# A change to a kernel

A Trainium2 kernel in raw Bass. Each change is traced through the code before it is run; then its result is given, and at the end why.

## The inputs

From the reference program:

~~~python
kernel_name = 'mk_recurrent_d2_jaxref_r8_2ba5a2'
~~~

The reference program's inputs, by name, type and shape:

~~~text
L0_attn_x: float32 [2, 1024, 128]
L0_attn_Wq: float32 [128, 128]
L0_attn_bq: float32 [128]
L0_attn_Wk: float32 [128, 128]
L0_attn_bk: float32 [128]
L0_attn_Wv: float32 [128, 128]
L0_attn_bv: float32 [128]
L0_attn_Wp: float32 [128, 128]
L0_attn_bp: float32 [128]
L0_attn_bias_table: float32 [249, 16]
L0_attn_temperature: float32 [1]
L0_ffn_router_w: float32 [8, 128]
L0_ffn_expert_bias: float32 [8]
L0_ffn_w1: float32 [8, 256, 128]
L0_ffn_w3: float32 [8, 256, 128]
L0_ffn_w2: float32 [8, 128, 256]
L0_ffn_sw1: float32 [2, 256, 128]
L0_ffn_sw3: float32 [2, 256, 128]
L0_ffn_sw2: float32 [2, 128, 256]
L1_attn_W_Q: float32 [128, 128]
L1_attn_W_K: float32 [128, 128]
L1_attn_W_V: float32 [128, 128]
L1_attn_W_O: float32 [128, 128]
L1_ffn_ln1_w: float32 [128]
L1_ffn_ln1_b: float32 [128]
L1_ffn_ln2_w: float32 [128]
L1_ffn_ln2_b: float32 [128]
L1_ffn_smha_sim: float32 [128, 8]
L1_ffn_smha_gates: float32 [8]
L1_ffn_q_proj: float32 [8, 128, 128]
L1_ffn_k_proj: float32 [8, 128, 128]
L1_ffn_v_proj: float32 [8, 128, 128]
L1_ffn_o_proj: float32 [8, 128, 128]
L1_ffn_moe_sim: float32 [128, 8]
L1_ffn_moe_gates: float32 [8]
L1_ffn_w1: float32 [8, 128, 128]
L1_ffn_w2: float32 [8, 128, 128]
~~~

## The kernel

This version passes the check below. Parts that the changes do not touch are left out, as marked.

~~~python
import math
from contextlib import ExitStack
import concourse.bass as bass
from concourse import mybir
F32 = mybir.dt.float32
BF16 = mybir.dt.bfloat16
F32R = mybir.dt.float32r
ALU = mybir.AluOpType
ACT = mybir.ActivationFunctionType
AX = mybir.AxisListType
P = 128
C = 128
BATCH, SEQ = 2, 1024
TOK = BATCH * SEQ
NT = TOK // P
NC = TOK // 512
# ... lines 17 to 19 left out
GROUPS = BATCH * NG
KT = SEQ // P
PARTS = 3
PAIRS = HG // 2
HALVES = 2 * GROUPS
# ... lines 25 to 29 left out
EXP = 8
# ... lines 31 to 73 left out
        for n, what in enumerate(s_units(layer, H)):
# ... lines 75 to 85 left out
def s_plan(layer):
    stream, ends = s_stream(layer)
    marks = [min(stands_before(layer, H, ends), len(stream)) if H + 1 < HALVES else len(stream) for H in range(HALVES)]
    plan = []
    for H in range(HALVES):
        part = stream[marks[H]:marks[H + 1] if H + 1 < HALVES else len(stream)]
# ... lines 92 to 94 left out
        for what in part:
# ... lines 96 to 98 left out
            here[i].append(what)
            done += cost(what)
        if layer == 1 and H == COMB_HALF:
            here[2].append(("C",))
        plan.append(here)
    return stream[:marks[0]], plan
def ring_of(layer):
    first, plan = s_plan(layer)
    place, n = {}, 0
    for what in first + [w for H in plan for step in H for w in step]:
        if what[0] != "K":
            place[what] = n
# ... lines 111 to 120 stand in the diff
        if n == plan["hs"]:
            order.extend([("hs", 2 * b), ("hs", 2 * b + 1)])
        if n == plan["z"]:
            order.extend([("z", 2 * b), ("z", 2 * b + 1)])
# ... lines 125 to 136 stand in the diff
    ctx = ExitStack()
    with ctx:
        def sb(name, shape, dt=F32):
            return ctx.enter_context(nc.sbuf_tensor(name, shape, dt))
        def sem(name):
            return ctx.enter_context(nc.semaphore(name))
        def dram(name, shape, dt):
            return nc.dram_tensor(name, shape, dt).ap()
        q_dram = [dram(f"q_dram{l}", (GROUPS * HG, ROWS, SEQ), BF16) for l in range(2)]
        k_dram = [dram(f"k_dram{l}", (GROUPS * HG, TROWS, SEQ), BF16) for l in range(2)]
        sum_dram = [dram(f"sum_dram{l}", (HALVES, HG, 512), F32) for l in range(2)]
# ... lines 148 to 150 left out
        def bank(n, lo=0, hi=512):
            return PS[:, n * 512 + lo:n * 512 + hi]
        xT = sb("xT", [P, TOK])
        xnT = sb("xnT", [P, TOK])
        n1T = sb("n1T", [P, TOK])
        ident = sb("ident", [P, P])
# ... lines 157 to 174 left out
        small = sb("small", [P, 10, NT])
# ... lines 176 to 184 left out
        with ExitStack() as over:
# ... lines 186 to 194 left out
            w12_hi = part("w12_hi", 8)
# ... lines 196 to 200 left out
        fw = sb("fw", [P, 6 * 1024])
# ... lines 202 to 210 left out
        V = at(64, 8).rearrange("p (g k c) -> p g k c", g=GROUPS, k=KT)
        sT1 = at(64, 8)
        Vst = at(72, 8).rearrange("p (s k j c) -> p s k j c", s=2, k=KT, j=HG)
# ... lines 214 to 217 left out
        xtok = at(32, 8).rearrange("p (t c) -> p t c", t=NT)
        ztok = at(40, 8).rearrange("p (t c) -> p t c", t=NT)
        zz = at(132, 8).rearrange("p (t c) -> p t c", t=NT)
        lrow = at(140, 2)
        q32, k32 = at(80, 8), at(88, 8)
        qsp = bf(100, 12).rearrange("p (a t) -> p a t", a=PARTS)
# ... lines 224 to 232 stand in the diff
                    tmp[:, 512 + 64 * b:512 + 64 * b + 64].rearrange("p (e t) -> p e t", e=EXP)]
            return [tmp[:, k * 128:(k + 1) * 128].rearrange("p (t e) -> p t e", e=EXP) for k in range(4)] + [
                tmp[:, 512:640].rearrange("p (e t) -> p e t", e=EXP)]
        stats = gate_tmp[:, 640:736].rearrange("p (t n) -> p t n", t=NT)
        tblr = at(124, 5)[0:HEADS, 0:REL]
        dfull = at(124, 5)[0:HEADS, 256:256 + DREV]
        dpart = at(124, 5)[0:HEADS, 640:1216].bitcast(BF16).rearrange("h (a n) -> h a n", a=PARTS)
        cwb = at(100, 16).rearrange("p (s t) -> p s t", s=2)
        fw0 = fw[:, 0:1536].rearrange("p (s n) -> p s n", s=2)
        fa = fw[:, 2048:3072].rearrange("p (s n) -> p s n", s=2)
        fg = fw[:, 3072:5120].rearrange("p (s n) -> p s n", s=4)
        x_r = [x_hi, x_lo]
        g_r = [g_hi_lo[:, 2048 * h:2048 * (h + 1)].rearrange("p (s n) -> p s n", s=4) for h in range(2)]
# ... lines 246 to 252 stand in the diff
        Xe = [at(72, 4), at(76, 4)]
        Xe_r = [e_hi_lo[:, h * TOK:(h + 1) * TOK].rearrange("p (s t) -> p s t", s=2) for h in range(2)]
        P1 = [at(108, 4), at(128, 4)]
        vtok = [at(96, 4).rearrange("p (k c) -> p k c", k=KT), at(140, 4).rearrange("p (k c) -> p k c", k=KT)]
        qT, kT, vT = [at(100, 4), fw[:, 0:1024]], [at(104, 4), fw[:, 1024:2048]], [at(108, 4), fw[:, 2048:3072]]
        attnT = at(112, 8)
        hsT = at(120, 8)
        PT = [at(132, 8).rearrange("p (k q) -> p k q", k=KT // 2), at(80, 16).rearrange("p (k q) -> p k q", k=KT)]
        Xo = at(72, 8).rearrange("p (s t) -> p s t", s=4)
# ... lines 262 to 268 stand in the diff
        gg = at(72, 8).rearrange("p (s t) -> p s t", s=4)
        otok = at(72, 8).rearrange("p (t c) -> p t c", t=NT)
        bq, bk, bp = cols[:, 0:1], cols[:, 1:2], cols[:, 2:3]
        ln_w = [cols[:, 3:4], cols[:, 5:6]]
        ln_b = [cols[:, 4:5], cols[:, 6:7]]
        temp, qscale = cols[:, 7:8], cols[:, 8:9]
        x_in = [sem(f"x_in{c}") for c in range(NC)]
# ... lines 276 to 278 left out
        var_ready, rstd_ready = sem("var_ready"), sem("rstd_ready")
# ... lines 280 to 285 left out
        qk_stored = [[sem(f"qk_stored{l}{b}") for b in range(BATCH)] for l in range(2)]
# ... lines 287 to 303 left out
        rw_in = [sem(f"rw_in{e}") for e in range(EXP)]
        x_made, x_used, x_ev, vt_ps, vt_ev = (sem(n) for n in ("x_made", "x_used", "x_ev", "vt_ps", "vt_ev"))
        s1_ps, s1_max, s1_exp, s1_p, turn_full, o1_ps, o1_ev = (sem(n) for n in (
            "s1_ps", "s1_max", "s1_exp", "s1_p", "turn_full", "o1_ps", "o1_ev"))
        turn_free = [sem(f"turn_free{n}") for n in range(2)]
        ew_split, ehi_made, elo_made, n2hi_made, n2lo_made, mw_hi, mw_split = (sem(n) for n in (
            "ew_split", "ehi_made", "elo_made", "n2hi_made", "n2lo_made", "mw_hi", "mw_split"))
        ox_made, ox_used, hs_ev = sem("ox_made"), sem("ox_used"), sem("hs_ev")
# ... lines 312 to 330 left out
        def turn_bank(what, lo=0, hi=512):
            return bank(4 + TURN[what] % 2, lo, hi)
        def wait_turn(eng, what):
            eng.wait_ge(turn_full, TURN[what] + 1)
# ... lines 335 to 338 left out
        def chunk(n):
            return slice(512 * n, 512 * (n + 1))
        def ffn_experts(eng, expert, chain=None, per=0):
# ... lines 342 to 354 left out
        def _(sp):
# ... lines 356 to 381 left out
            def store_qk(l, b):
# ... lines 383 to 390 left out
                for row, parts in K_ROWS:
                    for n in range(parts):
                        dst = bass.AP(tensor=k_dram[l].tensor, offset=(b * HEADS * TROWS + (row + n) * HD) * SEQ,
                                      ap=[[TROWS * SEQ, HEADS], [SEQ, HD], [1, SEQ]])
                        sp.dma_start(dst, ksp[:, n, b * SEQ:(b + 1) * SEQ]).then_inc(qk_stored[l][b], 16)
# ... lines 396 to 488 left out
            sp.wait_ge(drev_stored, 16 * PARTS * BATCH)
# ... lines 490 to 505 left out
            def proj_weights(n, name):
                if n == 0:
                    sp.wait_ge(att[0]["r_done"], HALVES)
                    sp.wait_ge(y_ev, NC)
                sp.dma_start(fw[:, n * 1024:(n + 1) * 1024].rearrange("p (e c) -> p e c", e=EXP),
                             a["L1_ffn_" + name].rearrange("e c h -> c e h")).then_inc(fw_in, 16)
            rows = [comb_dram[n].rearrange("(e t) k -> e (t k)", e=EXP) for n in (1, 2)]
            def load_rw(n, *experts):
                for e in experts:
                    sp.dma_start(rwb[e], rows[n][e].partition_broadcast(P)).then_inc(rw_in[e], 16)
            def comb_out():
                sp.wait_ge(att[1]["ring_free"], place[1]["C",] + 1)
# ... lines 518 to 528 left out
            sp.wait_ge(att[1]["st_ps"], HG * steps_before(1, HALVES))
            load_rw(0, 6, 7)
            sp.wait_ge(fw_in, 16 * 4)
            sp.wait_ge(att[1]["r_done"], HALVES)
            proj_weights(4, "w1")
            proj_weights(5, "w2")
            for b in range(BATCH):
                wait_read(sp, ("comb", b))
# ... lines 537 to 539 left out
                sp.wait_ge(ox_made, 16 * (b + 1))
                rows_b = comb_dram[2].rearrange("(b e t) k -> b e (t k)", b=BATCH, e=EXP)[b]
                for e in range(EXP):
                    sp.dma_start(rwb[e][:, b * SEQ:(b + 1) * SEQ], rows_b[e].partition_broadcast(P)).then_inc(rw_in[e], 16)
# ... lines 544 to 547 left out
            sp.wait_ge(stored, 16 * NC)
        @block.gpsimd
        def _(pool):
# ... lines 551 to 578 left out
            def attention(l):
# ... lines 580 to 586 left out
                def max_parts(H):
# ... lines 588 to 600 left out
                    g.tensor_tensor(part[2], rest, part[1], ALU.subtract).then_inc(A["mp_ready"], 1)
                def normalise(H):
                    G, h = H // 2, H % 2
                    pool.wait_ge(A["rb_in"], 16 * (H + 1))
                    g.tensor_tensor(OT[:, G, 512 * h:512 * (h + 1)], Osb[:, h, :], RB[l][:, h, :], ALU.mult).then_inc(A["r_done"], 1)
# ... lines 606 to 618 left out
            def weights_split(n, half):
# ... lines 620 to 625 left out
                for k in (0, 256):
                    own.link(g.tensor_copy(hi[:, k:k + 256], w[:, k:k + 256]))
                    g.tensor_tensor(lo[:, k:k + 256], w[:, k:k + 256], hi[:, k:k + 256], ALU.subtract).then_inc(ew_split, 1)
# ... lines 629 to 633 left out
            for c in range(NC):
                part = slice(512 * c, 512 * (c + 1))
                pool.wait_ge(xhi_made, c + 1)
                g.tensor_tensor(x_r[1][:, part], xnT[:, part], x_r[0][:, part], ALU.subtract).then_inc(xlo_made, 1)
            def gate_units(n, n_term, base, slot, kind):
# ... lines 639 to 641 left out
                for u in range(8):
                    pool.wait_ge(g_made, n_term + base + u + 1)
                    g_ = fg[:, u % 4, :]
                    g.tensor_tensor(g_, g_, cwb[:, slot, 512 * (u // 2):512 * (u // 2 + 1)], ALU.mult).then_inc(gw_made, 1)
# ... lines 646 to 650 left out
            g.tensor_tensor(w_e_lo[4], w, w_e_hi[4], ALU.subtract).then_inc(mw_split, 1)
            for c in range(NC):
                pool.wait_ge(n2hi_made, c + 1)
                g.tensor_tensor(n2_r[1][:, chunk(c)], xnT[:, chunk(c)], n2_r[0][:, chunk(c)], ALU.subtract).then_inc(n2lo_made, 1)
        @block.scalar
        def _(act):
            s = nc.scalar
            def copies(first, dst, count_from):
                for c in range(NC):
                    act.wait_ge(tr_ps, count_from + c + 1)
                    s.activation(dst(c), bank(first + c), ACT.Copy).then_inc(tr_ev, 1)
            def split_hi(l, b):
                part = slice(b * SEQ, (b + 1) * SEQ)
                for n, (src, dst) in enumerate(((q32, qsp), (k32, ksp))):
                    act.wait_ge(q_ev if n == 0 else k_ev, 4 * l + 2 * b + 2)
                    s.activation(dst[:, 0, part], src[:, part], ACT.Copy).then_inc(hi_done, 1)
                for n, (src, dst) in enumerate(((q32, qsp), (k32, ksp))):
                    act.wait_ge(rest_done, 4 * l + 2 * b + n + 1)
                    s.activation(dst[:, 1, part], src[:, part], ACT.Copy).then_inc(mid_done, 1)
            def rows_out(n, b_rows):
                act.wait_ge(rows_ps, n + 1)
                s.activation(lrow, bank(b_rows), ACT.Copy).then_inc(rows_ev, 1)
# ... lines 673 to 676 left out
            def attention(l):
                A = att[l]
                def evac(H):
# ... lines 680 to 682 left out
                    s.activation(Osb[:, H % 2, :], bank(7), ACT.Copy).then_inc(A["o_ev"], 1)
# ... lines 684 to 699 left out
            def root_var(n):
                act.wait_ge(var_ready, n)
                s.activation(small[:, 2, :], small[:, 1, :], ACT.Sqrt).then_inc(rstd_ready, 1)
            def root_squares(n):
                act.wait_ge(ss_ready, n)
                s.activation(gl[:, n, 128:152], gl[:, n, 128:152], ACT.Sqrt).then_inc(norm_ready, 1)
# ... lines 706 to 717 left out
            s.activation(w_r[:, 0, 0, 0:512], fw0[:, 0, 0:512], ACT.Copy).then_inc(whi_made, 1)
            for c in range(NC):
                part = slice(512 * c, 512 * (c + 1))
                s.activation(x_r[0][:, part], xnT[:, part], ACT.Copy).then_inc(xhi_made, 1)
            gate_exps(1)
            act.wait_ge(late_in, 16 * LATE_LOADS)
            s.activation(gl[:, 0, 0:2 * EXP], erow[:, 1:3, :].rearrange("p a e -> p (a e)"), ACT.Exp, scale=-1.0).then_inc(gate_exp, 1)
            def silu_units(n, n_term, base, slot, kind):
                start = n_term + base
                for u in range(8):
# ... lines 728 to 731 left out
                    if u == 4 and not (isinstance(n, int) and n == FFN_SEQ - 1):
                        act.wait_ge(f_w[1 - slot], (start + 8 - (8 if slot == 0 else 0)) + 16)
                        s.activation(w_r[:, 1 - slot, 0, 0:512], fw0[:, 1 - slot, 0:512], ACT.Copy).then_inc(whi_made, 1)
            act.wait_ge(cb_ev, 1)
            for b in range(BATCH):
# ... lines 737 to 739 left out
            for c in range(NC):
                s.activation(n1T[:, 512 * c:512 * (c + 1)], bank(4 + c), ACT.Silu).then_inc(y_ev, 1)
# ... lines 742 to 745 left out
            for b in range(BATCH):
                for c in (2 * b, 2 * b + 1):
                    act.wait_ge(k_ps, 4 + c + 1)
                    s.activation(k32[:, 512 * c:512 * (c + 1)], bank(4 + c), ACT.Copy).then_inc(k_ev, 1)
                split_hi(1, b)
            root_var(3)
            for c in range(NC):
                act.wait_ge(tr_ps, 16 + c + 1)
                s.activation(n1T[:, 512 * c:512 * (c + 1)], bank(4 + c), ACT.Identity, bias=ln_b[0], scale=ln_w[0]).then_inc(tr_ev, 1)
            act.wait_ge(tr_ev, 20)
            s.activation(zz.rearrange("p t c -> p (t c)"), n1T[:, :], ACT.Square).then_inc(sq_ready, 1)
            rows_out(1, 4)
            root_squares(1)
            attention(1)
            def projected(c):
                act.wait_ge(att[1]["pj_ps"], c + 1)
# ... lines 762 to 767 stand in the diff
                    if e >= 2:
                        act.wait_ge(x_used, b * EXP + e - 1)
                    s.activation(Xe_r[0][:, e % 2, :], Xe[e % 2], ACT.Copy).then_inc(ehi_made, 1)
# ... lines 771 to 795 stand in the diff
                        s.activation(xnT[:, chunk(c)], turn_bank(("z", c)), ACT.Identity, bias=ln_b[1], scale=ln_w[1])\
                            .then_inc(read_sem(("z", c)), 1)
# ... lines 798 to 803 stand in the diff
                if n == plan["rows"]:
                    wait_turn(act, ("rows", b))
                    s.activation(lrow2[b], turn_bank(("rows", b)), ACT.Copy).then_inc(read_sem(("rows", b)), 1)
# ... lines 807 to 815 stand in the diff
                    if i >= 2:
                        wait_turn(act, ("P", i - 2, int((i - 2) % KT >= 4)))
                    w = (qt + 1) * P
                    s.activation(P1[i % 2][:, 0:w], PS[:, 1024 * (i % 2):1024 * (i % 2) + w], ACT.Exp,
                                 bias=small[:, 4, i:i + 1], accum_out=small[:, 5, i:i + 1]).then_inc(s1_exp, 1)
                if 2 <= i < TILES + 2:
                    q, qt = i - 2, (i - 2) % KT
                    b, half = q // KT, qt // 4
                    if b == 1:
                        act.wait_ge(o1_ps, half + 1)
                    for part in range(1 + half):
                        k0, k1 = 4 * part, min(qt + 1, 4 * part + 4)
                        what = ("P", q, part)
# ... lines 829 to 850 stand in the diff
            for c in range(NC):
                act.wait_ge(fin_ps, c + 1)
                s.activation(otok[:, 4 * c:4 * c + 4, :].rearrange("p t c -> p (t c)"), bank(c), ACT.Copy).then_inc(fin_ev, 1)
        @block.vector
        def _(dve):
            own = Chain(dve, dve_own)
            v = nc.vector
            mean, var, rs, dd = small[:, 0, :], small[:, 1, :], small[:, 2, :], small[:, 3, :]
            def layer_norm(n, src, dst, ready=None):
                for t in range(NT):
                    if ready and t % 4 == 0:
                        ready(t // 4)
                    ins = v.bn_stats(stats[:, t, :], src[:, t, :])
                own.link(ins)
                own.link(v.tensor_tensor(dd, stats[:, :, 1], stats[:, :, 4], ALU.add))
                own.link(v.tensor_scalar(mean, dd, 0.5, None, ALU.mult))
                own.link(v.tensor_tensor(dd, stats[:, :, 1], stats[:, :, 4], ALU.subtract))
                own.link(v.scalar_tensor_tensor(dd, dd, 0.25, dd, ALU.mult, ALU.mult))
                own.link(v.tensor_tensor(var, stats[:, :, 2], stats[:, :, 5], ALU.add))
                own.link(v.scalar_tensor_tensor(var, var, 1.0 / C, dd, ALU.mult, ALU.add))
                v.tensor_scalar(var, var, LN_EPS, None, ALU.add).then_inc(var_ready, 1)
                dve.wait_ge(rstd_ready, n)
                own.link(v.reciprocal(rs, rs))
                for t in range(NT):
                    ins = v.tensor_scalar(dst[:, t, :], src[:, t, :], mean[:, t:t + 1], rs[:, t:t + 1], ALU.subtract, ALU.mult)
                    if t % 4 == 3:
                        ins.then_inc(z_ready, 1)
            def split_rest(l, b):
                part = slice(b * SEQ, (b + 1) * SEQ)
                for n, (src, dst) in enumerate(((q32, qsp), (k32, ksp))):
                    dve.wait_ge(hi_done, 4 * l + 2 * b + n + 1)
                    v.tensor_tensor(src[:, part], src[:, part], dst[:, 0, part], ALU.subtract).then_inc(rest_done, 1)
                for n, (src, dst) in enumerate(((q32, qsp), (k32, ksp))):
                    dve.wait_ge(mid_done, 4 * l + 2 * b + n + 1)
                    v.tensor_tensor(dst[:, 2, part], src[:, part], dst[:, 1, part], ALU.subtract).then_inc(split_done, 1)
# ... lines 886 to 909 left out
            def gate_shift(n):
# ... lines 911 to 921 left out
                v.tensor_tensor(gated[:, :, :], src[:, :, :], per_token(small[:, 7, tokens(n)], n), ALU.subtract).then_inc(gx_ready, 1)
            def gate_weights(n):
                _, top2, _, gated, comb = gate_bufs(n)
# ... lines 925 to 930 left out
                v.tensor_tensor(comb[:, :, :].rearrange("p e t -> p t e"), gated[:, :, :], per_token(small[:, 9, tokens(n)], n),
                                ALU.mult).then_inc(comb_ready, 1)
# ... lines 933 to 935 left out
            def gate(n):
# ... lines 937 to 948 left out
            def gate_logits(n):
# ... lines 950 to 954 left out
                own.link(v.tensor_tensor(lg[:, :, :], raw, per_token(gl[:, n, 128:144], n), ALU.mult))
                own.link(v.tensor_tensor(lg[:, :, :], lg[:, :, :], per_expert(gl[:, n, 144:152], n), ALU.mult))
                own.link(v.tensor_tensor(lg[:, :, :], lg[:, :, :], per_expert(erow[:, n, :], n), ALU.subtract))
            def second_raw(b):
                part, what = gl[:, 2 - 2 * b, :], ("logits", b)
                wait_turn(dve, what)
                src = turn_bank(what).rearrange("p (k c e) -> p c k e", k=4, c=NC)[:, 2 * b:2 * b + 2]
# ... lines 962 to 964 left out
                v.tensor_copy(part[:, 72:80], turn_bank(what, free, free + EXP)).then_inc(read_sem(what), 1)
            def second_logits(b):
# ... lines 967 to 972 left out
                own.link(v.tensor_tensor(lg[:, :, :], raw, per_token(part[:, 64:72], n), ALU.mult))
                own.link(v.tensor_tensor(lg[:, :, :], lg[:, :, :], per_expert(part[:, 72:80], n), ALU.mult))
                own.link(v.tensor_tensor(lg[:, :, :], lg[:, :, :], per_expert(erow[:, 2, :], n), ALU.subtract))
            def second_comb(b):
                what = ("comb", b)
                wait_turn(dve, what)
                v.tensor_copy(combT[:, :], turn_bank(what, 0, P)).then_inc(read_sem(what), 1)
            def second_stats(b):
                part = slice(KT * b, KT * (b + 1))
                m_, v_, d_ = small[:, 0, part], small[:, 1, part], small[:, 3, part]
# ... lines 983 to 991 stand in the diff
                own.link(v.scalar_tensor_tensor(d_, d_, 0.25, d_, ALU.mult, ALU.mult))
                own.link(v.tensor_tensor(v_, st[:, :, 2], st[:, :, 5], ALU.add))
                own.link(v.scalar_tensor_tensor(v_, v_, 1.0 / C, d_, ALU.mult, ALU.add))
                v.tensor_scalar(v_, v_, LN_EPS, None, ALU.add).then_inc(var_ready, 1)
            def second_norm(b):
                part = slice(KT * b, KT * (b + 1))
                dve.wait_ge(rstd_ready, 4 + b)
                own.link(v.reciprocal(small[:, 2, part], small[:, 2, part]))
                for t in range(KT):
                    n = KT * b + t
                    ins = v.tensor_scalar(ztok2[b][:, t, :], xtok2[b][:, t, :], small[:, 0, n:n + 1], small[:, 2, n:n + 1], ALU.subtract, ALU.mult)
# ... lines 1003 to 1015 stand in the diff
                    gate_shift(2 + b)
                if n == plan["comb"]:
                    gate_weights(2 + b)
                    second_comb(b)
            def attention(l):
# ... lines 1021 to 1086 left out
            for b in range(BATCH):
                for c in (2 * b, 2 * b + 1):
                    dve.wait_ge(q_ps, c + 1)
                    v.tensor_scalar(q32[:, 512 * c:512 * (c + 1)], bank(4 + c), bq, qscale, ALU.add, ALU.mult).then_inc(q_ev, 1)
                split_rest(0, b)
            values(0, 4)
            def weights_lo(n, slot):
                dve.wait_ge(whi_made, n + 1)
                v.tensor_tensor(w_r[:, slot, 1, 0:512], fw0[:, slot, 0:512], w_r[:, slot, 0, 0:512], ALU.subtract).then_inc(wlo_made, 1)
# ... lines 1096 to 1103 left out
            v.tensor_tensor(dpart[:, 2, :], dfull[:, :], dpart[:, 1, :], ALU.subtract).then_inc(drev_ready, 1)
# ... lines 1105 to 1113 left out
            v.tensor_tensor(simsq[:, :, :], router[:, 1:3, 0:EXP], router[:, 1:3, 0:EXP], ALU.mult).then_inc(gneg, 1)
            def ffn_units(n, n_term, base, slot, kind):
                start = n_term + base
                for u in range(8):
# ... lines 1118 to 1120 left out
                    v.tensor_tensor(fg[:, u % 4, :], bank(2 * (u % 2) + 1), fa[:, u % 2, :], ALU.mult).then_inc(g_made, 1)
                    if u == 4 and not (isinstance(n, int) and n == FFN_SEQ - 1):
                        weights_lo(n + 1, 1 - slot)
            dve.wait_ge(drev_stored, 16 * PARTS * BATCH)
            ffn_experts(dve, ffn_units)
            attention(0)
            for c in range(NC):
                dve.wait_ge(att[0]["pj_ps"], c + 1)
                part = slice(512 * c, 512 * (c + 1))
                dve.wait_ge(y_ev, c + 1)
                own.link(v.scalar_tensor_tensor(n1T[:, part], bank(c), bp, n1T[:, part], ALU.add, ALU.mult))
                v.tensor_tensor(xT[:, part], xT[:, part], n1T[:, part], ALU.add).then_inc(att[0]["pj_ev"], 1)
            layer_norm(2, xtok, ztok, lambda c: dve.wait_ge(tr_ev, 8 + c + 1))
            for b in range(BATCH):
                for c in (2 * b, 2 * b + 1):
                    dve.wait_ge(q_ps, 4 + c + 1)
                    v.tensor_scalar(q32[:, 512 * c:512 * (c + 1)], bank(c), 1.0 / math.sqrt(HD), None, ALU.mult).then_inc(q_ev, 1)
                split_rest(1, b)
            values(1, 0)
            dve.wait_ge(z_ready, 8)
            layer_norm(3, ztok, zz)
            gate_raw(1)
            invert_sums = attention(1)
            def values_back(b):
                for c in range(2):
# ... lines 1146 to 1173 stand in the diff
                    w = (i % KT + 1) * P
                    dve.wait_ge(s1_ps, i + 1)
                    v.reduce_max(small[:, 4, i:i + 1], PS[:, 1024 * (i % 2):1024 * (i % 2) + w], axis=AX.X, negate=True).then_inc(s1_max, 1)
                if i == 1:
                    values_back(1)
                if 1 <= i <= TILES:
                    q = i - 1
                    w = (q % KT + 1) * P
# ... lines 1182 to 1208 stand in the diff
            for c in range(NC):
                part = slice(512 * c, 512 * (c + 1))
                dve.wait_ge(fin_silu, c + 1)
                own.link(v.tensor_tensor(hsT[:, part], hsT[:, part], sT1[:, part], ALU.mult))
                v.tensor_tensor(hsT[:, part], hsT[:, part], xT[:, part], ALU.add).then_inc(fin_x, 1)
        @block.tensor
        def _(pe):
            def mm(out_, lhsT, rhs, start=True, stop=True):
                return nc.tensor.matmul(out_, lhsT, rhs, start=start, stop=stop)
            def split_mm(out_, w, x, start=True, stop=True):
                mm(out_, w[0], x[0], start=start, stop=False)
                mm(out_, w[0], x[1], start=False, stop=False)
                return mm(out_, w[1], x[0], start=False, stop=stop)
            def transposes(src, first, ready):
                for c in range(NC):
                    ready(c)
                    for k in range(4):
                        ins = nc.tensor.transpose(bank(first + c, P * k, P * (k + 1)), src(4 * c + k), ident[:, :])
                    ins.then_inc(tr_ps, 1)
            def project_qk(l, q_first, k_first, ready):
                for b in range(BATCH):
                    for w, first, done in ((wq, q_first, q_ps), (wk, k_first, k_ps)):
                        for c in (2 * b, 2 * b + 1):
                            ready(c)
                            mm(bank(first + c), w[:, l, :], xnT[:, 512 * c:512 * (c + 1)]).then_inc(done, 1)
            def project_v(l, first, ready):
                for c in range(NC):
# ... lines 1236 to 1240 left out
            def comb_T(n, b_):
                pe.wait_ge(comb_ready, n + 1)
                nc.tensor.transpose(bank(b_, 0, P), gate_bufs(n)[4][:, :, :].rearrange("p e t -> p (e t)"), ident[:, :]).then_inc(cb_ps, 1)
# ... lines 1244 to 1261 left out
            def attention(l):
# ... lines 1263 to 1284 left out
                def ring_unit(what):
# ... lines 1286 to 1302 left out
                    elif what[0] == "M":
                        mm(bank(U % RING, 0, P)[0:48, :], mparts[:, what[1] % 2, :], identb[:, :]).then_inc(A["ring_full"], 1)
                    else:
                        nc.tensor.transpose(bank(U % RING, 0, P), gate_bufs(1)[4][:, :, :].rearrange("p e t -> p (e t)"),
                                            ident[:, :]).then_inc(A["ring_full"], 1)
# ... lines 1308 to 1347 left out
                if l == 0:
                    pe.wait_ge(y_ev, NC)
# ... lines 1350 to 1436 left out
            for b in range(BATCH):
                for e in range(EXP):
                    if b == 0 and e in (PROJECT, PROJECT + 1):
                        for c in (2 * (e - PROJECT), 2 * (e - PROJECT) + 1):
                            if c == 0:
                                pe.wait_ge(att[1]["o_ev"], HALVES)
# ... lines 1443 to 1445 left out
                    if b == 1 and e == 0:
                        pe.wait_ge(x_ev, 4)
                        pe.wait_ge(vt_ev, 2)
                    pe.wait_ge(elo_made, b * EXP + e + 1)
# ... lines 1450 to 1453 left out
                    ins.then_inc(x_used, 1)
                    if b == 1 and e == 0:
                        pe.wait_ge(att[1]["pj_ev"], NC)
# ... lines 1457 to 1472 left out
            def p_transposes(q):
                qt = q % KT
                pe.wait_ge(s1_p, q + 1)
                for part in range(1 + (qt >= 4)):
# ... lines 1477 to 1481 left out
                    ins.then_inc(turn_full, 1)
            def attended(n):
# ... lines 1484 to 1486 left out
                if half:
                    wait_read(pe, ("P", KT * b + 7, 0))
                if n == 0:
                    pe.wait_ge(vt_ev, 8)
                else:
                    pe.wait_ge(o1_ev, n)
# ... lines 1493 to 1495 left out
                ins.then_inc(o1_ps, 1)
            def second_chain(b, plan, n):
                if n == plan["hs"]:
                    for c in (2 * b, 2 * b + 1):
                        pe.wait_ge(hs_ev, c + 1)
                        take_turn(("hs", c))
                        for k in range(4):
                            t = 4 * c + k
                            ins = nc.tensor.transpose(turn_bank(("hs", c), P * k, P * (k + 1)), hsT[:, t * P:(t + 1) * P], ident[:, :])
                        ins.then_inc(turn_full, 1)
                if n == plan["z"]:
                    for c in (2 * b, 2 * b + 1):
                        pe.wait_ge(z_ready, 12 + c + 1)
                        take_turn(("z", c))
                        for k in range(4):
                            ins = nc.tensor.transpose(turn_bank(("z", c), P * k, P * (k + 1)), ztok2[b][:, 4 * (c % 2) + k, :], ident[:, :])
                        ins.then_inc(turn_full, 1)
                if n == plan["rows"]:
                    what = ("rows", b)
                    pe.wait_ge(sq_ready, 2 + b)
                    take_turn(what)
                    b0 = 4 + TURN[what] % 2
                    for c in (2 * b, 2 * b + 1):
                        dst = PS[32 * c:32 * (c + 1), 512 * b0:512 * (b0 + 1)]
                        mm(dst, router[:, 2, :], xnT[:, chunk(c)], stop=False)
                        ins = mm(dst, sum_col[:, :], zz2[b][:, chunk(c % 2)], start=False)
                    ins.then_inc(turn_full, 1)
                if n == plan["logits"]:
                    what = ("logits", b)
                    wait_read(pe, ("rows", b))
                    take_turn(what)
                    for k in range(4):
                        nc.tensor.transpose(turn_bank(what, P * k, P * (k + 1)), lrow2[b][:, P * k:P * (k + 1)], ident[:, :])
                    free = 64 * (1 - b)
                    mm(turn_bank(what, free, free + EXP), ones[:, :], simsq[:, 1, :]).then_inc(turn_full, 1)
                if n == plan["comb"]:
# ... lines 1532 to 1538 stand in the diff
                if i < TILES:
                    scores(i)
                if i == 0:
# ... lines 1542 to 1558 stand in the diff
            for b in range(BATCH):
                pe.wait_ge(n2lo_made, 2 * (b + 1))
                for u in range(2 * EXP + MOE_LAG):
                    if u < 2 * EXP:
                        U, e, c = 16 * b + u, u // 2, u % 2
                        if U >= 4:
# ... lines 1565 to 1570 stand in the diff
                        pe.wait_ge(i_g, D + 1)
# ... lines 1572 to 1579 stand in the diff
                    t = 4 * c + k
                    ins = nc.tensor.transpose(bank(c, P * k, P * (k + 1)), hsT[:, t * P:(t + 1) * P], ident[:, :])
                ins.then_inc(fin_ps, 1)
_NAMES = ["L0_attn_x", "L0_attn_Wq", "L0_attn_bq", "L0_attn_Wk", "L0_attn_bk", "L0_attn_Wv", "L0_attn_bv", "L0_attn_Wp",
          "L0_attn_bp", "L0_attn_temperature", "L0_ffn_expert_bias", "L1_ffn_ln1_w", "L1_ffn_ln1_b", "L1_ffn_ln2_w",
          "L1_ffn_ln2_b", "L1_ffn_smha_sim", "L1_ffn_smha_gates", "L1_ffn_q_proj", "L1_ffn_k_proj", "L1_ffn_v_proj",
# ... lines 1586 to 1612 left out
~~~

## The check

Each version is built for the chip and then run in the instruction-level simulator with its race detector on. The run must end, and the outputs must be finite and agree with the reference within bounds. A version can fail by a data race, a semaphore race, a deadlock, NaN or inf, wrong values, a read of memory that it has not written, or a refusal by the build. The simulator fills memory that was never written with NaN and refuses most reads of bytes that still belong to an earlier tile.

## Change 1, to the kernel above

~~~diff
--- before.py
+++ after.py
@@ -111,10 +111,15 @@
             n += 1
     return place, n
 TILES = BATCH * KT
-STEPS = TILES + 8
-VALUES_AT, PROJECT_AT = 6, 8
-CHAIN_0 = {"hs": 17, "z": 19, "rows": 20, "logits": 21, "comb": 23}
-CHAIN_1 = {"hs": 0, "z": 4, "rows": 6, "logits": 8, "comb": 12}
+VALUES_AT = 6
+MULTIPLY = {}
+for _n, (_first, _per) in enumerate(((7, 2), (11, 4), (15, 2), (19, 4))):
+    for _e in range(EXP):
+        MULTIPLY.setdefault(_first + _e // _per, []).append((_n, _e))
+SUMS_AT = {12: 0, 14: 1, 20: 2, 22: 3}
+STEPS = 23
+CHAIN_0 = {"hs": 14, "stats": 15, "sqrt": 15, "norm": 16, "z": 17, "split": 19, "rows": 18, "logits": 19, "gate": 20, "comb": 21}
+CHAIN_1 = {"hs": 22, "stats": 23, "sqrt": 23, "norm": 23, "z": 26, "split": 29, "rows": 28, "logits": 30, "gate": 31, "comb": 33}
 def turn_places():
     order = []
     def chain(b, plan, n):
@@ -125,12 +130,11 @@
         for name in ("rows", "logits", "comb"):
             if n == plan[name]:
                 order.append((name, b))
-    for i in range(STEPS):
+    for i in range(STEPS + 2 * EXP):
         if 2 <= i < TILES + 2:
             order.extend([("P", i - 2, part) for part in range(1 + ((i - 2) % KT >= 4))])
         chain(0, CHAIN_0, i)
-    for u in range(2 * EXP + 3):
-        chain(1, CHAIN_1, u)
+        chain(1, CHAIN_1, i)
     return {what: n for n, what in enumerate(order)}
 TURN = turn_places()
 def block_net(nc, a, out):
@@ -224,9 +228,11 @@
         ksp = bf(112, 12).rearrange("p (a t) -> p a t", a=PARTS)
         gate_tmp = at(129, 3)
         gate1_tmp = fw[:, 5 * 1024:6 * 1024]
+        gate2_tmp = n1T[:, 0:768]
+        stats2 = n1T[:, 768:768 + 6 * NT].rearrange("p (t n) -> p t n", t=NT)
         RB = [fw[:, n * 1024:(n + 1) * 1024].rearrange("p (s q) -> p s q", s=2) for n in (0, 4)]
         def gate_bufs(n):
-            tmp = gate1_tmp if n == 1 else gate_tmp
+            tmp = gate1_tmp if n == 1 else gate2_tmp if n >= 2 else gate_tmp
             if n >= 2:
                 b = n - 2
                 return [tmp[:, k * 128 + 64 * b:k * 128 + 64 * b + 64].rearrange("p (t e) -> p t e", e=EXP) for k in range(4)] + [
@@ -246,7 +252,7 @@
         w_r = w_hi_lo[:, :].rearrange("p (s h n) -> p s h n", s=2, h=2)
         fwo = fw[:, 3 * 1024:4 * 1024].rearrange("p (e c) -> p e c", e=EXP)
         w_e_hi = [w_hi_lo[:, n * 1024:(n + 1) * 1024].rearrange("p (e c) -> p e c", e=EXP) for n in range(3)]
-        w_e_hi += [None] + [w12_hi[:, n * 1024:(n + 1) * 1024].rearrange("p (e c) -> p e c", e=EXP) for n in range(2)]
+        w_e_hi += [None, w12_hi[:, 0:1024].rearrange("p (e c) -> p e c", e=EXP)]
         w_e_lo = [fw_lo[:, n * 1024:(n + 1) * 1024].rearrange("p (e c) -> p e c", e=EXP) for n in range(6)]
         rw_at = (0, 8, 16, 32, 48, 56, 24, 40)
         rwb = [at(k, 8) for k in rw_at]
@@ -262,7 +268,7 @@
         xtok2 = [at(96, 4).rearrange("p (t c) -> p t c", t=KT), at(140, 4).rearrange("p (t c) -> p t c", t=KT)]
         ztok2 = [at(100, 4).rearrange("p (t c) -> p t c", t=KT), fw[:, 0:1024].rearrange("p (t c) -> p t c", t=KT)]
         zz2 = [fw[:, 2048:3072], fw[:, 1024:2048]]
-        lrow2 = [fw[:, 1024:1536], fw[:, 2048:2560]]
+        lrow2 = [n1T[:, 1024:1536], n1T[:, 1536:2048]]
         fw2 = fw[:, 5 * 1024:6 * 1024].rearrange("p (e c) -> p e c", e=EXP)
         n2_r = [e_hi_lo[:, h * TOK:(h + 1) * TOK] for h in range(2)]
         ga = at(112, 8).rearrange("p (s t) -> p s t", s=4)
@@ -762,6 +768,12 @@
                 if c == 0:
                     act.wait_ge(att[1]["v_staged"], GROUPS)
                 s.activation(sT1[:, 512 * c:512 * (c + 1)], bank(6 + c % 2), ACT.Copy).then_inc(att[1]["pj_ev"], 1)
+            def second_qv(b):
+                act.wait_ge(x_used, b * EXP + EXP)
+                for c in range(2):
+                    s.activation(qT[b][:, chunk(c)], bank(c), ACT.Copy, scale=1.0 / math.sqrt(C)).then_inc(x_ev, 1)
+                for c in range(2):
+                    s.activation(vT[b][:, chunk(c)], bank(4 + c), ACT.Copy).then_inc(x_ev, 1)
             for b in range(BATCH):
                 for e in range(EXP):
                     act.wait_ge(x_made, b * EXP + e + 1)
@@ -771,25 +783,23 @@
                     if b == 0 and e in (PROJECT, PROJECT + 1):
                         for c in (2 * (e - PROJECT), 2 * (e - PROJECT) + 1):
                             projected(c)
-                act.wait_ge(x_used, b * EXP + EXP)
-                for c in range(2):
-                    s.activation(qT[b][:, chunk(c)], bank(c), ACT.Copy, scale=1.0 / math.sqrt(C)).then_inc(x_ev, 1)
-                for c in range(2):
-                    s.activation(vT[b][:, chunk(c)], bank(4 + c), ACT.Copy).then_inc(x_ev, 1)
+                    if b == 1 and e == 0:
+                        second_qv(0)
+            second_qv(1)
             def chain(b, plan, n):
                 if n == plan["hs"]:
                     for c in (2 * b, 2 * b + 1):
                         wait_turn(act, ("hs", c))
                         dst = xtok2[b][:, 4 * (c % 2):4 * (c % 2) + 4, :].rearrange("p t c -> p (t c)")
                         s.activation(dst, turn_bank(("hs", c)), ACT.Copy).then_inc(read_sem(("hs", c)), 1)
-                if n == plan["hs"] + 1:
-                    act.wait_ge(var_ready, 4 + b)
-                    part = slice(KT * b, KT * (b + 1))
-                    s.activation(small[:, 2, part], small[:, 1, part], ACT.Sqrt).then_inc(rstd_ready, 1)
                     if b == 0:
                         act.wait_ge(fw_in, 16 * 6)
                         w = fw[:, 4 * 1024:5 * 1024].rearrange("p (e c) -> p e c", e=EXP)
                         s.activation(w_e_hi[4], w, ACT.Copy).then_inc(mw_hi, 1)
+                if n == plan["sqrt"]:
+                    act.wait_ge(var_ready, 4 + b)
+                    part = slice(KT * b, KT * (b + 1))
+                    s.activation(small[:, 2, part], small[:, 1, part], ACT.Sqrt).then_inc(rstd_ready, 1)
                 if n == plan["z"]:
                     for c in (2 * b, 2 * b + 1):
                         wait_turn(act, ("z", c))
@@ -798,6 +808,7 @@
                     for c in (2 * b, 2 * b + 1):
                         wait_read(act, ("z", c))
                     s.activation(zz2[b], xnT[:, b * SEQ:(b + 1) * SEQ], ACT.Square).then_inc(sq_ready, 1)
+                if n == plan["split"]:
                     act.wait_ge(o1_ps, 4)
                     for c in (2 * b, 2 * b + 1):
                         s.activation(n2_r[0][:, chunk(c)], xnT[:, chunk(c)], ACT.Copy).then_inc(n2hi_made, 1)
@@ -807,9 +818,13 @@
                 if n == plan["logits"]:
                     wait_read(act, ("logits", b))
                     s.activation(gl[:, 2 - 2 * b, 64:80], gl[:, 2 - 2 * b, 64:80], ACT.Sqrt).then_inc(norm_ready, 1)
-                if n == plan["logits"] + 1:
+                if n == plan["gate"]:
                     gate_exps(3 + b)
             for i in range(STEPS):
+                if (i - VALUES_AT - 1) % 4 == 0 and 0 <= (i - VALUES_AT - 1) // 4 < NC:
+                    n = (i - VALUES_AT - 1) // 4
+                    act.wait_ge(o1_ps, n + 1)
+                    s.activation(attnT[:, chunk(n)], bank(6), ACT.Copy).then_inc(o1_ev, 1)
                 if i < TILES:
                     b, qt = i // KT, i % KT
                     act.wait_ge(s1_max, i + 1)
@@ -829,22 +844,19 @@
                         wait_turn(act, what)
                         s.activation(PT[half][:, k0:k1, (qt % 4) * P:(qt % 4 + 1) * P],
                                      turn_bank(what, 0, (k1 - k0) * P).rearrange("p (k q) -> p k q", q=P), ACT.Copy).then_inc(read_sem(what), 1)
-                if i >= VALUES_AT + 1 and (i - VALUES_AT - 1) % 4 == 0 and (i - VALUES_AT - 1) // 4 < NC:
-                    n = (i - VALUES_AT - 1) // 4
-                    act.wait_ge(o1_ps, n + 1)
-                    s.activation(attnT[:, chunk(n)], bank(6), ACT.Copy).then_inc(o1_ev, 1)
                 chain(0, CHAIN_0, i)
+                chain(1, CHAIN_1, i)
             for b in range(BATCH):
                 for u in range(2 * EXP):
                     U = 16 * b + u
+                    if b == 0:
+                        chain(1, CHAIN_1, STEPS + u)
                     act.wait_ge(i_ps, U + 1)
                     if U < 4:
                         act.wait_ge(ox_made, 4 * EXP)
                     else:
                         act.wait_ge(i_g, U - 3)
                     s.activation(ga[:, U % 4, :], bank(U % 4), ACT.Gelu).then_inc(i_gelu, 1)
-                    if b == 0:
-                        chain(1, CHAIN_1, u)
             for c in range(NC):
                 act.wait_ge(moe_ev, c + 1)
                 s.activation(hsT[:, 512 * c:512 * (c + 1)], hsT[:, 512 * c:512 * (c + 1)], ACT.Silu).then_inc(fin_silu, 1)
@@ -983,9 +995,9 @@
                 for c in (2 * b, 2 * b + 1):
                     wait_read(dve, ("hs", c))
                 for t in range(KT):
-                    ins = v.bn_stats(stats[:, KT * b + t, :], xtok2[b][:, t, :])
+                    ins = v.bn_stats(stats2[:, KT * b + t, :], xtok2[b][:, t, :])
                 own.link(ins)
-                st = stats[:, part, :]
+                st = stats2[:, part, :]
                 own.link(v.tensor_tensor(d_, st[:, :, 1], st[:, :, 4], ALU.add))
                 own.link(v.tensor_scalar(m_, d_, 0.5, None, ALU.mult))
                 own.link(v.tensor_tensor(d_, st[:, :, 1], st[:, :, 4], ALU.subtract))
@@ -1003,13 +1015,13 @@
                     if t % 4 == 3:
                         ins.then_inc(z_ready, 1)
             def chain(b, plan, n):
-                if n == plan["hs"] + 1:
+                if n == plan["stats"]:
                     second_stats(b)
-                if n == plan["hs"] + 2:
+                if n == plan["norm"]:
                     second_norm(b)
                 if n == plan["logits"]:
                     second_raw(b)
-                if n == plan["logits"] + 1:
+                if n == plan["gate"]:
                     second_logits(b)
                     gate_first(2 + b)
                     gate_second(2 + b)
@@ -1146,28 +1158,32 @@
                     dve.wait_ge(vt_ps, b * 2 + c + 1)
                     v.tensor_copy(vtok[b][:, 4 * c:4 * c + 4, :].rearrange("p k c -> p (k c)"), bank(6 + c)).then_inc(vt_ev, 1)
             dve.wait_ge(att[1]["av_done"], steps_before(1, HALVES))
-            for b in range(BATCH):
-                tok = slice(b * SEQ, (b + 1) * SEQ)
-                for e in range(EXP + 1):
-                    if b == 0 and e == 2:
-                        invert_sums(HALVES - 1)
-                    if e < EXP:
-                        if e >= 2:
-                            dve.wait_ge(elo_made, b * EXP + e - 1)
-                        dve.wait_ge(rw_in[e], 16)
-                        v.tensor_tensor(Xe[e % 2], n1T[:, tok], rwb[e][:, tok], ALU.mult).then_inc(x_made, 1)
-                    if e >= 1:
-                        dve.wait_ge(ehi_made, b * EXP + e)
-                        v.tensor_tensor(Xe_r[1][:, (e - 1) % 2, :], Xe[(e - 1) % 2], Xe_r[0][:, (e - 1) % 2, :],
-                                        ALU.subtract).then_inc(elo_made, 1)
-                    if b == 1 and e == 2:
-                        values_back(0)
+            def second_k(b):
                 dve.wait_ge(x_used, b * EXP + EXP)
                 for c in range(2):
                     v.tensor_copy(kT[b][:, chunk(c)], bank(2 + c)).then_inc(vt_ev, 1)
-            for i in range(STEPS + 1):
-                if i >= PROJECT_AT + 4 and (i - PROJECT_AT) % 4 == 0:
-                    n = (i - PROJECT_AT) // 4 - 1
+            for x in range(BATCH * EXP + 1):
+                if x == 2:
+                    invert_sums(HALVES - 1)
+                if x < BATCH * EXP:
+                    b, e = x // EXP, x % EXP
+                    tok = slice(b * SEQ, (b + 1) * SEQ)
+                    if x >= 2:
+                        dve.wait_ge(elo_made, x - 1)
+                    dve.wait_ge(rw_in[e], 16)
+                    v.tensor_tensor(Xe[x % 2], n1T[:, tok], rwb[e][:, tok], ALU.mult).then_inc(x_made, 1)
+                if x >= 1:
+                    dve.wait_ge(ehi_made, x)
+                    v.tensor_tensor(Xe_r[1][:, (x - 1) % 2, :], Xe[(x - 1) % 2], Xe_r[0][:, (x - 1) % 2, :],
+                                    ALU.subtract).then_inc(elo_made, 1)
+                if x == EXP + 1:
+                    second_k(0)
+                if x == EXP + 2:
+                    values_back(0)
+            second_k(1)
+            for i in range(STEPS):
+                if i in SUMS_AT:
+                    n = SUMS_AT[i]
                     dve.wait_ge(ox_used, EXP * (n + 1))
                     v.tensor_tensor(hsT[:, chunk(n)], bank(7), xnT[:, chunk(n)], ALU.add).then_inc(hs_ev, 1)
                 if i < TILES:
@@ -1182,27 +1198,24 @@
                     dve.wait_ge(s1_exp, q + 1)
                     own.link(v.reciprocal(small[:, 6, q:q + 1], small[:, 5, q:q + 1]))
                     v.tensor_scalar(P1[q % 2][:, 0:w], P1[q % 2][:, 0:w], small[:, 6, q:q + 1], None, ALU.mult).then_inc(s1_p, 1)
-                if PROJECT_AT <= i < STEPS:
-                    n, k = (i - PROJECT_AT) // 4, (i - PROJECT_AT) % 4
+                for n, e in MULTIPLY.get(i, ()):
+                    x = EXP * n + e
                     dve.wait_ge(o1_ev, n + 1)
-                    for e in (2 * k, 2 * k + 1):
-                        x = EXP * n + e
-                        if x >= 4:
-                            dve.wait_ge(ox_used, x - 3)
-                        v.tensor_tensor(Xo[:, x % 4, :], attnT[:, chunk(n)], rwb[e][:, chunk(n)], ALU.mult).then_inc(ox_made, 1)
-                if i == CHAIN_0["hs"] + 1:
-                    wait_turn(dve, ("P", TILES - 1, 1))
+                    if x >= 4:
+                        dve.wait_ge(ox_used, x - 3)
+                    v.tensor_tensor(Xo[:, x % 4, :], attnT[:, chunk(n)], rwb[e][:, chunk(n)], ALU.mult).then_inc(ox_made, 1)
                 chain(0, CHAIN_0, i)
+                chain(1, CHAIN_1, i)
             for b in range(BATCH):
                 for u in range(2 * EXP):
                     U, e, c = 16 * b + u, u // 2, u % 2
+                    if b == 0:
+                        chain(1, CHAIN_1, STEPS + u)
                     dve.wait_ge(i_gelu, U + 1)
                     if U >= 4:
                         dve.wait_ge(i_used, U - 3)
                     dve.wait_ge(rw_in[e], 32 + 16 * b)
                     v.tensor_tensor(gg[:, U % 4, :], ga[:, U % 4, :], rwb[e][:, chunk(2 * b + c)], ALU.mult).then_inc(i_g, 1)
-                    if b == 0:
-                        chain(1, CHAIN_1, u)
                 dve.wait_ge(i_used, 16 * (b + 1))
                 for c in (2 * b, 2 * b + 1):
                     v.tensor_tensor(hsT[:, chunk(c)], bank(6 + c % 2), hsT[:, chunk(c)], ALU.add).then_inc(moe_ev, 1)
@@ -1532,7 +1545,7 @@
                     what = ("comb", b)
                     pe.wait_ge(comb_ready, 3 + b)
                     take_turn(what)
-                    nc.tensor.transpose(turn_bank(what, 0, P), gate_tmp[:, 512:640], ident[:, :]).then_inc(turn_full, 1)
+                    nc.tensor.transpose(turn_bank(what, 0, P), gate2_tmp[:, 512:640], ident[:, :]).then_inc(turn_full, 1)
             pe.wait_ge(x_ev, 8)
             pe.wait_ge(vt_ev, 6)
             for i in range(STEPS):
@@ -1542,17 +1555,16 @@
                     value_transposes(1)
                 if 2 <= i < TILES + 2:
                     p_transposes(i - 2)
-                if PROJECT_AT <= i:
-                    n, k = (i - PROJECT_AT) // 4, (i - PROJECT_AT) % 4
-                    if n and k == 0:
+                for n, e in MULTIPLY.get(i - 1, ()):
+                    x = EXP * n + e
+                    if n and e == 0:
                         pe.wait_ge(hs_ev, n)
-                    for e in (2 * k, 2 * k + 1):
-                        x = EXP * n + e
-                        pe.wait_ge(ox_made, x + 1)
-                        mm(bank(7), fwo[:, e, :], Xo[:, x % 4, :], start=e == 0, stop=e == EXP - 1).then_inc(ox_used, 1)
+                    pe.wait_ge(ox_made, x + 1)
+                    mm(bank(7), fwo[:, e, :], Xo[:, x % 4, :], start=e == 0, stop=e == EXP - 1).then_inc(ox_used, 1)
                 if i >= VALUES_AT and (i - VALUES_AT) % 4 == 0 and (i - VALUES_AT) // 4 < NC:
                     attended((i - VALUES_AT) // 4)
                 second_chain(0, CHAIN_0, i)
+                second_chain(1, CHAIN_1, i)
             pe.wait_ge(mw_split, 1)
             pe.wait_ge(s1_exp, TILES)
             MOE_LAG = 3
@@ -1565,6 +1577,8 @@
                             pe.wait_ge(i_gelu, U - 3)
                         split_mm(bank(U % 4), [w_e_hi[4][:, e, :], w_e_lo[4][:, e, :]],
                                  [n2_r[h][:, chunk(2 * b + c)] for h in range(2)]).then_inc(i_ps, 1)
+                    if b == 0:
+                        second_chain(1, CHAIN_1, STEPS + u)
                     if u >= MOE_LAG:
                         d = u - MOE_LAG
                         D, e, c = 16 * b + d, d // 2, d % 2
@@ -1572,8 +1586,6 @@
                         if d < 2:
                             pe.wait_ge(moe_ev, 2) if b else pe.wait_ge(o1_ev, 4)
                         mm(bank(6 + c), fw2[:, e, :], gg[:, D % 4, :], start=e == 0, stop=e == EXP - 1).then_inc(i_used, 1)
-                    if b == 0:
-                        second_chain(1, CHAIN_1, u)
             for c in range(NC):
                 pe.wait_ge(fin_x, c + 1)
                 for k in range(4):
~~~

### Trace

1. The hunks in order.
- Constants: `STEPS` 24→23; new `MULTIPLY`, `SUMS_AT`, finer chain plans.
- `turn_places`: one range of 39 steps for both chains.
- `gate2_tmp`, `stats2`, `lrow2` move into `n1T` columns 0:768, 768:864, 1024:2048.
- `w_e_hi` loses entry 5.
- Scalar: `second_qv`, called for b=0 inside b=1 e=0; the per-b wait on `x_used` goes. The `attnT` copy moves to the start of a step; chain 1 also runs in the `STEPS` loop.
- Vector: one loop over x=0..16 with `second_k`; sums and multiplies follow tables; the wait on `("P", TILES - 1, 1)` goes.
- PE: multiplies one step after the vector engine; chain 1 is called before the second matmul.

2. Turn order. PE issues P, then chain 0, then chain 1 in each step, and `turn_places` appends in that order. P ends at i=17. Chain 1 has hs 22, z 26, rows 28, logits 30, comb 33, all below 39. The later loops use `STEPS + u`, so u=0 is 23 and u=10 is comb. The order table agrees with the issue order.

3. Multiply schedule: can it deadlock? n=0 runs at vector steps 7..10, n=1 at 11 and 12, n=2 at 15..18, n=3 at 19 and 20. PE follows at 8..11, 12..13, 16..19, 20..21.
- Vector step 12 first sums n=0 (`ox_used` 8, given by PE step 11). x=15 then waits for `ox_used` 12, which is PE step 12, x=8..11. PE step 12 waits for `hs_ev` 1, already given.
- Step 20 sums n=2 (`ox_used` 24, PE step 19); x=31 waits for 28, which is PE step 20.
- Step 22 sums n=3 (`ox_used` 32, PE step 21).
`attended` at PE 6, 10, 14, 18 is copied out at scalar 7, 11, 15, 19, at the head of the step, before the vector multiply needs `o1_ev`. No cycle appears.

4. Chain waits. Chain 0: PE hs at 14 needs `hs_ev` 2, the first work of vector step 14. Stats and sqrt share step 15, norm is 16, PE z is 17, rows 18, logits 19. Chain 1 at 23: the vector engine does stats (`var_ready` 5), then norm waits for `rstd_ready` 5; the scalar engine calls its chain before its Gelu, so the sqrt comes. That closes.

5. Moved buffers. Does anything still read `n1T`? The last visible read is `v.tensor_tensor(Xe[x % 2], n1T[:, tok], ...)` at x=15, on the vector engine before `stats2` at step 15. The scalar writer of `lrow2` has waited for `x_made` 16. The dropped P wait guarded `gate_tmp` at 129..132, inside `P1[1]` at 128..132; those buffers no longer live there. `zz2[1]` (1024:2048 of `fw`) no longer shares with `lrow2[0]`, and `kT[1]` is dead by step 26. Comb for b=0 transposes all 128 columns 512:640, and the b=1 half holds old finite `n1T` values.

6. Bank 7 at the second matmul: d=1 waits for `i_g` 2 and `o1_ev` 4. PE has already waited for `hs_ev` 4 in chain 1's hs step at 22, so the sum has read bank 7. Bank 6 is closed by `o1_ev`.

7. `rw_in`: the b=1 loads can be issued after comb at u=10, while vector waits for 32 on experts 5..7 are still ahead. Before the change comb stood at u=12 with expert 7 ahead, so the question is of the same kind as before; the deciding sync lines are left out.

8. The Xe loop, vector side. At x=8 `Xe[0]` is rewritten: `dve.wait_ge(elo_made, x - 1)` asks 7, so the low part of x=6 is done, and `ehi_made` 7 was waited for at x=7. `Xe` itself is safe.

9. The Xe loop, scalar side: who frees `Xe_r[0][:, e % 2, :]`? The guard is `if e >= 2: act.wait_ge(x_used, b * EXP + e - 1)`. For b=0, e=7 it asks 6, so x=0..5 are consumed. For b=1, e=0 the guard is skipped. The old code had `act.wait_ge(x_used, b * EXP + EXP)` at the end of b=0, so all eight were consumed. In the new code that wait is in `second_qv(0)`, called at the end of the body of b=1 e=0, after `s.activation(Xe_r[0][:, e % 2, :], Xe[e % 2], ACT.Copy)`.

10. So x=8 overwrites slot 0, which holds x=6, whose use is signalled by `x_used` 7. Does another path order it? `x_made` 9 comes from the vector engine, whose waits up to there are `elo_made` 7, `ehi_made` 7 and `rw_in[0]`; `ehi_made` 7 carries only `x_used` 5. The engines run independently unless a semaphore stands between them, as the Trainium skill says in its architecture overview. The vector write of `Xe_r[1]` slot 0 for x=8 needs only `ehi_made` 9 and inherits the same gap. x=9 is covered, since `second_qv(0)` has waited for `x_used` 8.

11. One visible path could cover it: `projected(c)` waits for `pj_ps` at e = `PROJECT` and `PROJECT + 1`. PE does the projection of an expert before that expert's own Xe products, so only `PROJECT + 1` = 7 would imply that x=6 has been read, given that matmuls complete in order. The value of `PROJECT` is left out. With a smaller value nothing orders the write.

12. Is overlap likely in time? PE does three-pass products per expert, several outputs of 512 columns, while the scalar copy of 1024 elements takes about 1 µs by the skill's 0.833 ns per element. The scalar engine, released at `x_used` 6, can finish x=7 and reach x=8 while PE still reads x=6.

13. Weighing: schedule, turns and moved buffers hold. The found fault is a scalar write to `Xe_r[0]` slot 0 at b=1 e=0 against PE's read for x=6, with its `x_used` wait now behind it. The forecast is a data race, with the unseen `PROJECT` as the main doubt.

Verdict before the run: it fails with a data race (chance of passing: 22 in 100).

### Result

The version failed with a data race.

~~~text
RaceCondition: Single-core race (core 0)
WRITE(e_hi_lo) without proper synchronization with prior op READ(e_hi_lo) which is PE instruction #5090, but this WRITE is only synchronized with PE instructions through #5075.
Prior Instruction I-14766 :  PE Matmult out=[dt.float32@PS_set+2048:[[4096, 128], [1, 512]]] in=[dt.float32r@e_hi_lo_set:[[4096, 128], [1, 512]], dt.float32r@fw_lo_set+2816:[[6144, 128], [1, 128]]] start_tensor_calc=False stop_tensor_calc=False tile_size=(128, 128) tile_position=(0, 0) 
Current Instruction I-3810 : ACT Activation wait:S[x_made]>=9 out=[dt.float32r@e_hi_lo_set:[[4096, 128], [1, 1024]]] in=[dt.float32@arena_set+18432:[[36864, 128], [1, 1024]], 0, 1, 0] func=ActivationFunctionType.Copy  update:S[ehi_made]++1
~~~

## Trying a fix

Steps 9 and 10 found it: ACT I-3810, released by `x_made` 9, rewrites slot 0 of `e_hi_lo` while PE I-14766 (#5090) reads it; ACT is synchronised only through #5075. The guard must compare the running index, so that this copy waits for `x_used` 7.

~~~diff
--- before.py
+++ after.py
@@ -778,5 +778,5 @@
                 for e in range(EXP):
                     act.wait_ge(x_made, b * EXP + e + 1)
-                    if e >= 2:
+                    if b * EXP + e >= 2:
                         act.wait_ge(x_used, b * EXP + e - 1)
                     s.activation(Xe_r[0][:, e % 2, :], Xe[e % 2], ACT.Copy).then_inc(ehi_made, 1)
~~~

At b=1, e=0 the copy now waits for `x_used` 7, the last use of slot 0; the low part inherits this through `ehi_made` 9. PE reaches 7 and 8 without the new copy, so no cycle appears. What remains is a fault hidden behind this one, chiefly the `rw_in` counts, since comb of b=1 now comes two units earlier. The moved `n1T` buffers look ordered, so a pass is likelier. Chance of passing: 77 in 100.

The patched version passed the check.

The run confirms that the added wait closes the reported race and that no deadlock, wrong value or further race shows in the simulator; the patched version was not run on a chip. The patch cures the fault with the order that slot reuse needs. It gives up only the overlap of the copy of x=8 with the product of x=6. A wait for `x_used` 8 before that copy would also serve, with more order.

## Why change 1 failed

The rule is in the message, and in the Trainium skill's "The Big Picture": engines run in parallel unless a semaphore stands between them. Before the change, the wait for all eight uses at the end of b=0 stood in for the guard that b=1, e=0 skips. A chip could multiply expert 6 by the data of x=8, likely giving wrong values; not run.

The trace in hindsight. Steps 9 and 10 hold and decided it. The weight offset 2816 = 2×1024 + 6×128 in the message, the third weight block at expert 6, confirms that the read belongs to x=6. Step 11 left `PROJECT` open; the result settles that no such path covered the write. Step 12 argued likely overlap on timing; the checker needs only the missing order. Step 7 rested on left-out lines about `rw_in`; the patched version's simulator pass shows no failure there. The second write named in step 10, to `Xe_r[1]`, is ordered in the patched version through `ehi_made` 9.

To carry over. When a loop-end wait is moved into the next outer trip, check the first inner trips whose guard is skipped by `if e >= 2`: recount which use of the recycled slot each write must follow, over the joined index.
